# A change to a kernel

A Trainium2 kernel in raw Bass. Each change is traced through the code before it is run; then its result is given, and at the end why.

## The kernel

This version passes the check below. Parts that the changes do not touch are left out, as marked.

~~~python
import math
from contextlib import ExitStack
import numpy as np
import concourse.bass as bass
from concourse import mybir
F32 = mybir.dt.float32
F32R = mybir.dt.float32r
ACT = mybir.ActivationFunctionType
ALU = mybir.AluOpType
AX = mybir.AxisListType
B, C, L = 32, 32, 512
P = 128
R = P // C
T = L // R
G = 4
NGROUP = B // G
TOK = B * C
# ... lines 18 to 23 stand in the diff
CONV_EPS = 1e-8
HD, NH, NKV = 128, 32, 8
GQ = NH // NKV
MASKED = -1e30
R0_SCALE = 1.0 / float(np.sqrt(HD))
# ... lines 29 to 44 left out
FFN_BANK = (4, 5, 6, 7, 0, 1, 2, 3)
# ... lines 46 to 70 left out
    return np.repeat(np.eye(R, dtype=np.float32), C, 0)
# ... lines 72 to 74 left out
NE, RANK, TOPK = 8, 16, 2
NGATE = 32
# ... lines 77 to 84 left out
def yarn_tables():
# ... lines 86 to 88 left out
    low = max(math.floor(corr_dim(32.0)), 0)
    high = min(math.ceil(corr_dim(1.0)), dim - 1)
# ... lines 91 to 116 left out
def build(nc, a, out):
    ctx = ExitStack()
    with ctx:
        place = {}
        def sb(name, shape):
            at = place[name] = -(-nc.sbuf_base // 32) * 32
# ... lines 123 to 125 left out
        def rounded(name, shape, where, skip=0):
            return nc.alloc_sbuf_tensor_at(name, shape, F32R, offset=place[where] + 4 * skip)
        def sem(name):
            return ctx.enter_context(nc.semaphore(name))
        ps = ctx.enter_context(nc.psum_tensor("ps", [P, 8, 512], F32))
# ... lines 131 to 144 left out
        fresh = sb("fresh", [P, B, R, C])
# ... lines 146 to 156 left out
        ARENA = 18496
        arena = sb("arena", [P, ARENA])
# ... lines 159 to 161 left out
            def take(self, *shape, parts=P):
                n = int(np.prod(shape))
                v = arena[0:parts, self.at:self.at + n]
                self.at += n
                assert self.at <= ARENA, self.at
                if len(shape) == 1:
                    return v
                names = "abcd"[:len(shape)]
                return v.rearrange(f"p ({' '.join(names)}) -> p {' '.join(names)}", **dict(zip(names, shape)))
# ... lines 171 to 173 left out
            def take(self, *shape):
                n = int(np.prod(shape))
                v = spare[:, self.at:self.at + n]
                self.at += n
                assert self.at <= NSPARE, self.at
                names = "abcd"[:len(shape)]
                return v.rearrange(f"p ({' '.join(names)}) -> p {' '.join(names)}", **dict(zip(names, shape)))
# ... lines 181 to 185 left out
        sp1.at = sp0.at
# ... lines 187 to 191 left out
        sp2.at = sp0.at
        late = sp2.take(4, TOK)
        sp3 = Spare()
        sp3.at = sp0.at
# ... lines 196 to 205 left out
        setup.at = 2048
# ... lines 207 to 218 left out
        warm = setup.take(1)
        att0 = Region()
        rot = att0.take(2, 2, HALF)
# ... lines 222 to 230 stand in the diff
        stat = att0.take(2, 2, 16)
        ffn = Region()
        ffn.at = 2048
        nat = ffn.take(NTILE, NAT0)
        gate_a = ffn.take(NTILE, NGATE)
        gate_b = ffn.take(NTILE, NGATE)
        gate_p = ffn.take(NTILE, NE, NGATE)
        vote = ffn.take(8, NTILE, NE)
        both = ffn.take(NTILE, 2, NE)
        col = ffn.take(8, NTILE)
        count = ffn.take(2, 2 * NE)
# ... lines 242 to 261 left out
        spot = acts[:, 2 * 16 * C:2 * 16 * C + 2 * HALF].rearrange("p (n t) -> p n t", n=2)
        assert 2 * 16 * C + 2 * HALF <= 2 * NACT
        rot_ring = [rot1[:, 0], rot1[:, 1], spot]
        att1b = Region()
        att1b.at = att1.at - GQ * TOK
        wo1 = [att1b.take(GQ, R * P), att1b.take(GQ, R * P),
               rot1.rearrange("p a n t -> p (a n t)").rearrange("p (g n) -> p g n", g=GQ)]
        probs1_t = fresh[:, :, :, :].rearrange("p b r c -> p (b r c)").rearrange(
            "p (a g j q) -> p a g j q", a=NTILE, g=GQ, j=G)
        made = fresh[:, :, :, :].rearrange("p b r c -> p (b r c)")
        w_nope = made[:, 0:2048].rearrange("p (a b) -> p a b", a=16)
        w_kb = made[:, 2048:3072].rearrange("p (a b) -> p a b", a=16)
        w_v = made[:, 3072:4096].rearrange("p (a b) -> p a b", a=NH)
# ... lines 275 to 280 stand in the diff
        s_stream = [sem(f"stream_pair{i}_loaded") for i in range(NGROUP // 2)]
        s_const = sem("constants_made")
        s_style = sem("style_product_done")
# ... lines 284 to 300 left out
        s_zero = sem("zeros_made")
# ... lines 302 to 304 left out
        s_wlo = sem("l0_weights_split")
# ... lines 306 to 308 left out
        s_rot = sem("l0_rotary_products_done")
        s_rope = sem("l0_rotary_sum_done")
        s_v = sem("l0_values_copied")
        s_score = sem("l0_scores_done")
        s_pull = sem("scores_turned")
# ... lines 314 to 318 left out
        s_prob = sem("probabilities_ready")
        s_pt = sem("probabilities_turned")
        s_pv = sem("l0_pv_done")
        s_hhi = sem("l0_heads_rounded")
        s_head = sem("l0_heads_split")
        s_proj = sem("l0_projection_done")
        s_fresh = sem("l0_fresh_added")
# ... lines 326 to 369 left out
        def done(net, per):
            return net * per
        block = ctx.enter_context(nc.Block())
        def tokens_of(g):
            return xt[:, :, g * P:(g + 1) * P].rearrange("t r (b c) -> t b r c", b=G)
        def tokens_hi(g):
            return xt_hi[:, :, g * P:(g + 1) * P].rearrange("t r (b c) -> t b r c", b=G)
        def tokens_lo(g):
            return xt_lo[:, g, :, :].rearrange("t r (b c) -> t b r c", b=G)
        def turned(p):
            return ps[:, TURN[p], :].rearrange("t (b r c) -> t b r c", b=G, r=R)
        def part(i):
            return 2 * i - 1 if i else 0
        def part_o(i):
# ... lines 384 to 391 stand in the diff
                acc = wblk[:, net, b:b + n, :]
                t = tmp[:, 0:n * C].rearrange("p (n c) -> p n c", c=C)
                for k in range(TAPS):
# ... lines 395 to 397 left out
                    if k:
                        last = eng.tensor_tensor(acc, acc, t, ALU.add)
# ... lines 400 to 405 left out
        def _(sp):
# ... lines 407 to 415 left out
            for i in range(NGROUP // 2):
                pair = slice(2 * i * G, 2 * (i + 1) * G)
                sp.dma_start(stream[:, pair, :], a["x"][:, pair, :]).then_inc(s_stream[i], 16)
# ... lines 419 to 422 left out
            def load_qkv(i):
                sp.wait_ge(s_wlo, R * part(i))
# ... lines 425 to 430 left out
            for i in range(NKV):
                sp.wait_ge(s_wlo, R * part_o(i))
                sp.dma_start(stage1[:, 0:GQ * R * P], a["w_o"][i].rearrange("d g r t -> d (g r t)"))\
# ... lines 434 to 440 left out
            sp.dma_start(f0_main, a["f0_main"]).then_inc(s_fw[0], 16)
            sp.dma_start(f0_out, a["f0_out"]).then_inc(s_fw[0], 16)
            sp.dma_start(f0_rows[:, 0, :], a["f0_rows"]).then_inc(s_fw[0], 16)
# ... lines 444 to 450 stand in the diff
            sp.dma_start(a1_in, a["a1_in"]).then_inc(s1_w, 16)
            sp.dma_start(wq1[:, :, 0:ROT], a["a1_pe"]).then_inc(s1_w, 16)
            sp.dma_start(a1_ln[:, 0, :], a["a1_ln"]).then_inc(s1_w, 16)
# ... lines 454 to 468 left out
            for i in range(NGROUP // 2):
                pair = slice(2 * i * G, 2 * (i + 1) * G)
                sp.wait_ge(s_added[3], 2 * i + 2)
                sp.dma_start(out[:, pair, :], stream[:, pair, :]).then_inc(s_out, 16)
# ... lines 473 to 475 left out
        def _(pe):
# ... lines 477 to 488 left out
            def conv_stack(net, between):
# ... lines 490 to 509 left out
                for i in range(NGROUP // 2):
# ... lines 511 to 546 left out
                    for p in range(2):
# ... lines 548 to 553 left out
                        for j in range(G):
                            last = pe.transpose(ps[:, TURN[p], j * P:(j + 1) * P], act4[:, p, j, :], ident[:, :])
                        last.then_inc(s_turn, 1)
# ... lines 557 to 570 stand in the diff
                            if k == 0:
                                pe.wait_ge(s_wlo, R * part(i) + r + 1)
# ... lines 573 to 634 stand in the diff
                    for p in range(2):
                        pe.wait_ge(s_xt[p], NGROUP // 4)
                    keys_queries(0, range(2))
                conv_stack(0, first_keys)
                keys_queries(0, range(2, 1 + GQ))
                for p in range(2):
# ... lines 641 to 667 stand in the diff
                net = 2 * n + 1
                def token_products(m):
                    if m == 0:
# ... lines 671 to 679 left out
                for m in range(1, NTILE):
                    token_products(m)
                def main(k):
                    half, r_out = k // 4, k % 4
# ... lines 684 to 686 left out
                def lora(k):
                    half, r_out = k // 4, k % 4
# ... lines 689 to 711 left out
            def attention1():
                def project(m):
                    if m == 0:
                        pe.wait_ge(s1_w, 80)
                    pe.wait_ge(s_xt[m % 2], done(2, 4) + m // 2 + 1)
                    o = ps[:, m // 2, (m % 2) * 256:(m % 2) * 256 + QA + QK1]
                    for r in range(R):
                        last = pe.matmul(o, xt[:, r, m * P:(m + 1) * P], a1_in[:, r, :],
                                         start=(r == 0), stop=(r == R - 1))
                    if m % 2:
                        last.then_inc(s1_nat, 1)
# ... lines 723 to 758 left out
                def queries(i, tiles):
                    for k in tiles:
                        if k >= 4 or i:
                            pe.wait_ge(s1_rot, 8 * i + k - 3)
                        g, half = k // 2, k % 2
                        pe.matmul(ps[0:QK1, (0, 1, 2, 7)[k % 4], :], wq1[:, GQ * i + g, :],
                                  qa_t[:, half * HALF:(half + 1) * HALF], start=True, stop=True).then_inc(s1_q, 1)
                def scores(i):
                    pe.wait_ge(s1_rope, 8 * (i + 1))
                    for t in range(2):
                        if i:
                            pe.wait_ge(s_pull, SOFT0 + 2 * (i - 1) + t + 1)
                        for m in range(4):
                            for j in range(G):
                                b = (4 * t + m) * G + j
                                last = pe.matmul(ps[32 * j:32 * j + 32, 3 + t, m * P:(m + 1) * P],
                                                 keys_t[0:QK1, b * C:(b + 1) * C],
                                                 q1[i % 2][0:QK1, :, b * C:(b + 1) * C], start=True, stop=True)
                        last.then_inc(s_score, 1)
                def pv(i):
                    for half in range(2):
                        pe.wait_ge(s1_place, 2 * i + half + 1)
                        if i:
                            pe.wait_ge(s1_head, 2 * i + half - 1)
                        for m in range(4):
                            q = 4 * half + m
                            for g in range(GQ):
                                last = pe.matmul(ps[32 * g:32 * g + 32, 5 + half, m * P:(m + 1) * P],
                                                 values1[:, q, :], probs1_t[:, q, g, :, :].rearrange("k j q -> k (j q)"),
                                                 start=True, stop=True)
                        last.then_inc(s1_pv, 1)
# ... lines 790 to 807 left out
                for n in range(8):
                    half, r_out = n // 4, n % 4
                    for i in range(8):
                        last = pe.matmul(ps[:, FFN_BANK[n], :], wcomb[:, i, r_out, :],
                                         latent(i)[:, half * HALF:(half + 1) * HALF], start=(i == 0), stop=(i == 7))
                    last.then_inc(s1_out, 1)
            def turn_back(stage, half_ready, all_ready):
                for g in range(NGROUP):
                    for what, count in {0: half_ready, NGROUP // 2: all_ready}.get(g, ()):
                        pe.wait_ge(what, count)
                    if g >= 2:
                        pe.wait_ge(s_added[stage], g - 1)
                    for j in range(G):
                        last = pe.transpose(ps[:, TURN[g % 2], j * P:(j + 1) * P],
# ... lines 822 to 828 stand in the diff
            turn_back(2, ((s1_oact, 2), (s1_odve, 2)), ((s1_oact, 4), (s1_odve, 4)))
            ffn(1)
            turn_back(3, ((s_fact[1], 2), (s_fdve[1], 2)), ((s_fact[1], 4), (s_fdve[1], 4)))
        @block.scalar
        def _(act):
# ... lines 834 to 840 left out
            def conv_stack(net):
                act.wait_ge(s_scales, 1 if net == 0 else 2)
                for i in range(NGROUP // 2):
                    for layer, p in CONV_STEPS:
# ... lines 845 to 848 left out
                        bank = ps[:, WIDE[p][0] if wide else NARROW[p], :]
                        dst = [act1[:, p], act2[:, p, 0], act3[:, p, 0], act4[:, p]][layer]
                        off = 0 if layer == 3 else 1
                        act.wait_ge(s_conv[layer], done(net, 16) + 2 * g + 1 if wide else done(net, 8) + g + 1)
                        for j in range(G):
                            b = g * G + j
                            bias = cbias[:, net, 3:4] if layer == 3 else mid_bias[:, net, layer, b:b + 1]
                            last = act.activation(dst[:, j, off:off + T], bank[:, j * T:(j + 1) * T],
# ... lines 857 to 860 left out
                    if net:
                        act.activation(tokens_of(g), turned(0), ACT.Copy).then_inc(s_xt[0], 1)
                    else:
                        act.activation(tokens_hi(g), turned(0), ACT.Copy).then_inc(s_xhi, 1)
                        for r in ((0, 1), (2, 3), (), ())[i]:
# ... lines 866 to 878 stand in the diff
                    act.wait_ge(s_qkv, 10 * i)
                    act.wait_ge(s_vt, 4 * ((i - 1) // 2) + 4)
                    n = wcols(i)
                    stage = stage1.rearrange("p (r n) -> p r n", r=R)
                    for r in range(R):
                        act.activation(w_hi[:, r, 0:n], stage[:, r, 0:n], ACT.Copy).then_inc(s_whi, 1)
# ... lines 885 to 911 stand in the diff
                width = (NAT0, NAT1)[n]
                for q in range(4):
                    act.wait_ge(s_nat[n], q + 1)
                    act.activation(nat[:, 2 * q:2 * q + 2, 0:width],
                                   ps[:, q, :].rearrange("p (a b) -> p a b", a=2)[:, :, 0:width],
                                   ACT.Copy).then_inc(s_natc[n], 1)
# ... lines 918 to 929 left out
                for k in range(0, 8, 2):
                    half, r_out = k // 4, k % 4
# ... lines 932 to 936 left out
            def attention1():
                def copy_projection(q):
                    act.wait_ge(s1_nat, q + 1)
                    act.activation(nat1[:, 2 * q:2 * q + 2, :],
                                   ps[:, q, :].rearrange("p (a b) -> p a b", a=2)[:, :, 0:QA + QK1],
                                   ACT.Copy).then_inc(s1_natc, 1)
                def copy_query_weights(q):
                    act.wait_ge(s1_wq, q + 1)
                    act.activation(wq1[:, 16 * q:16 * q + 16, ROT:QK1],
                                   ps[:, 4 + q, :].rearrange("p (h l) -> p h l", l=LAT), ACT.Copy).then_inc(s1_wqc, 1)
# ... lines 947 to 980 left out
                def exponentials(i):
                    for t in range(2):
                        if t == 0:
                            act.wait_ge(s_shift, SOFT0 + i + 1)
                        else:
                            act.wait_ge(s1_shift, i + 1)
                        x = probs1[:, t, :, :].rearrange("p a b -> p (a b)")
                        act.activation(x, x, ACT.Exp, scale=R1_SCALE).then_inc(s_exp, 1)
# ... lines 989 to 997 left out
                def heads_out(i):
                    for half in range(2):
                        act.wait_ge(s1_pv, 2 * i + half + 1)
                        act.activation(latent(i)[:, half * HALF:(half + 1) * HALF], ps[:, 5 + half, :],
                                       ACT.Copy).then_inc(s1_head, 1)
# ... lines 1003 to 1014 left out
                for k in range(0, 8, 2):
                    half, r_out = k // 4, k % 4
                    act.wait_ge(s1_out, k + 1)
                    act.activation(fresh[:, half * 16:half * 16 + 16, r_out, :],
                                   ps[:, FFN_BANK[k], :].rearrange("p (b c) -> p b c", c=C),
                                   ACT.Copy).then_inc(s1_oact, 1)
# ... lines 1021 to 1029 left out
        def _(dve):
# ... lines 1031 to 1051 left out
            for layer in range(LAYER):
                rows = slice(C * layer, C * layer + C)
                last = dve.tensor_tensor(ssq[rows, :, layer, :], s4[rows, :, layer, :], s4[rows, :, layer, :], ALU.mult)
            last.then_inc(s_sq, 1)
            def scales(ns):
# ... lines 1057 to 1063 left out
                for k in range(3):
                    src = s4 if k == 1 else d4
# ... lines 1066 to 1077 left out
            def conv_stack(net):
                for i in range(NGROUP // 2):
                    for layer, p in CONV_STEPS:
# ... lines 1081 to 1084 left out
                        bank = ps[:, WIDE[p][1] if wide else NARROW[p], :]
                        dst = [act1[:, p], act2[:, p, 1], act3[:, p, 1], act4[:, p]][layer]
# ... lines 1087 to 1104 left out
                    if net:
                        dve.tensor_copy(tokens_of(g), turned(1)).then_inc(s_xt[1], 1)
# ... lines 1107 to 1111 left out
                    dve.tensor_tensor(tokens_lo(g - 1), turned(0), tokens_hi(g - 1).bitcast(F32), ALU.subtract)\
                        .then_inc(s_xt[0], 1)
            def soft_pull(i, n0, probs):
                for t in range(2):
                    dve.wait_ge(s_score, n0 + 2 * i + t + 1)
                    dve.transpose(probs[:, t, :, :].rearrange("p a b -> p (a b)"), ps[:, 3 + t, :])\
                        .then_inc(s_pull, 1)
            def soft_max(i, n0, probs, stat):
                for t in range(2):
                    dve.wait_ge(s_masked, n0 + 2 * i + t + 1)
                    dve.tensor_reduce(stat[:, t, 0, :], probs[:, t, :, :], AX.X, ALU.max).then_inc(s_max, 1)
            def soft_sum(i, n0, probs, stat):
                for t in range(2):
# ... lines 1125 to 1140 stand in the diff
                def rotate(i, k):
                    dve.wait_ge(s_qkv, 10 * i + k + 1)
# ... lines 1143 to 1149 stand in the diff
                        src, dst = slice(64 * h, 64 * h + 64), slice(64 - 64 * h, 128 - 64 * h)
# ... lines 1151 to 1197 stand in the diff
                    x = stream[:, g * G:(g + 1) * G, :]
                    dve.tensor_tensor(x, ps[:, TURN[g % 2], :].rearrange("p (b t) -> p b t", t=T), x, ALU.add)\
                        .then_inc(s_added[stage], 1)
            def over(x, shape):
                return x.unsqueeze(len(shape) - 1).broadcast_to(shape)
            def choose(v, first, second, m1, m2, key, top):
                shape = [P, NTILE, NE]
                rank = rank_const[:, :].unsqueeze(1).broadcast_to(shape)
                for src, hot, most in ((v, first, m1), (key, second, m2)):
                    ch.link(dve.tensor_reduce(most, src, AX.X, ALU.max))
                    ch.link(dve.tensor_tensor(hot, src, over(most, shape), ALU.is_equal))
# ... lines 1209 to 1213 left out
            def gate0():
                row = lambda k, n: f0_rows[:, 0, k:k + n]
                tiles = [P, NTILE, NGATE]
# ... lines 1217 to 1225 left out
                dve.tensor_reduce(col[:, 1, :], gate_b, AX.X, ALU.add).then_inc(s_gate[0], 1)
# ... lines 1227 to 1241 left out
                dve.tensor_tensor(col[:, 4, :], col[:, 3, :], col[:, 2, :], ALU.subtract).then_inc(s_both, 1)
# ... lines 1243 to 1261 left out
            def gate1():
# ... lines 1263 to 1266 left out
                dve.tensor_tensor(p, nat[:, :, 0:NE], over(col[:, 0, :], shape), ALU.subtract).then_inc(s_gate[1], 1)
# ... lines 1268 to 1279 left out
            def ffn(n):
                (gate0, gate1)[n]()
                for k in range(1, 8, 2):
                    half, r_out = k // 4, k % 4
                    dve.wait_ge(s_ffn[n], k + 1)
                    dst = fresh[:, half * 16:half * 16 + 16, r_out, :]
                    src = ps[:, FFN_BANK[k], :].rearrange("p (b c) -> p b c", c=C)
# ... lines 1287 to 1291 left out
            def attention1():
# ... lines 1293 to 1300 left out
                dve.tensor_reduce(rms[:, 1, :], t1[:, :, 0:LAT], AX.X, ALU.add).then_inc(s1_sq, 1)
# ... lines 1302 to 1311 left out
                dve.tensor_tensor(q, q, over(rms[:, 2, :], [P, NTILE, QA]), ALU.mult).then_inc(s1_qn, 1)
# ... lines 1313 to 1316 left out
                def rotate(i, k):
# ... lines 1318 to 1325 left out
                    dve.tensor_tensor(y[0:ROT, 1], y[0:ROT, 1], rope1c[0:ROT, 1, :].unsqueeze(1)
                                      .broadcast_to([ROT, HALF // C, C]), ALU.mult).then_inc(s1_rot, 1)
# ... lines 1328 to 1332 left out
                def turn_flat(i):
                    for t in range(2):
                        dve.wait_ge(s_prob, SOFT0 + 2 * i + t + 1)
# ... lines 1336 to 1341 left out
                for i in range(8):
# ... lines 1343 to 1345 left out
                    for k in range(8):
                        if i + 2 < 8:
                            rotate(i + 2, k)
                        if k == 1:
                            soft_max(i, SOFT0, probs1, stat1)
                            dve.wait_ge(s_max, SOFT0 + 2 * i + 2)
                            dve.tensor_tensor(probs1[:, 1], probs1[:, 1], stat1[:, 1, 0, :].unsqueeze(2)
                                              .broadcast_to([P, 16, C]), ALU.subtract).then_inc(s1_shift, 1)
# ... lines 1354 to 1357 left out
                for k in range(1, 8, 2):
                    half, r_out = k // 4, k % 4
# ... lines 1360 to 1365 left out
            dve.wait_ge(s_wlo, R * 2 * NKV)
# ... lines 1367 to 1374 left out
            dve.wait_ge(s_score, SOFT0 + 16)
# ... lines 1376 to 1382 left out
        def _(pool):
            ch = Chain(pool, pool_steps)
            pool.memset(fresh[:, :, :, :], 0.0).then_inc(s_zero, 1)
# ... lines 1386 to 1388 left out
            def split_qkv(i):
                n = wcols(i)
                src = stage if i else stage0
                for r in range(R):
                    pool.wait_ge(s_whi, R * part(i) + r + 1)
                    pool.tensor_tensor(w_lo[:, r, 0:n], src[:, r, 0:n], w_hi[:, r, 0:n].bitcast(F32),
                                       ALU.subtract).then_inc(s_wlo, 1)
# ... lines 1396 to 1414 left out
            def soft_mask(i, n0, probs):
                for t in range(2):
                    pool.wait_ge(s_pull, n0 + 2 * i + t + 1)
                    pool.tensor_tensor(probs[:, t], probs[:, t], causal[:, :].unsqueeze(1)
                                       .broadcast_to([P, 16, C]), ALU.add).then_inc(s_masked, 1)
            def soft_shift(i, n0, probs, stat, tiles=(0, 1)):
                for t in tiles:
                    pool.wait_ge(s_max, n0 + 2 * i + t + 1)
                    pool.tensor_tensor(probs[:, t], probs[:, t], stat[:, t, 0, :].unsqueeze(2)
                                       .broadcast_to([P, 16, C]), ALU.subtract).then_inc(s_shift, 1)
            def soft_scale(i, n0, probs, stat):
                for t in range(2):
                    pool.wait_ge(s_recip, n0 + 2 * i + t + 1)
                    pool.tensor_tensor(probs[:, t], probs[:, t], stat[:, t, 1, :].unsqueeze(2)
                                       .broadcast_to([P, 16, C]), ALU.mult).then_inc(s_prob, 1)
            def attention1():
                pool.wait_ge(s1_wcc, 8)
                pool.wait_ge(s1_wqc, 2)
                pool.memset(made, 0.0).then_inc(s1_zero, 1)
                pool.wait_ge(s1_zero, 1)
                def rope_add(i, k):
                    n = 8 * i + k
                    pool.wait_ge(s1_rot, n + 1)
                    if i >= 2 and k == 0:
                        pool.wait_ge(s_score, SOFT0 + 2 * (i - 1))
                    pool.tensor_tensor(q1[i % 2][0:QK1, k // 2, (k % 2) * HALF:(k % 2 + 1) * HALF],
                                       rot_ring[n % 3][0:QK1, 0, :], rot_ring[n % 3][0:QK1, 1, :],
                                       ALU.add).then_inc(s1_rope, 1)
# ... lines 1443 to 1453 left out
            def attention0():
                def rope_add(i, k):
                    n = 10 * i + k
                    pool.wait_ge(s_rot, n + 1)
                    if i and k == 0:
                        pool.wait_ge(s_score, 2 * i)
                    chunk, half = k % (1 + GQ), k // (1 + GQ)
                    pool.tensor_tensor(qk[:, chunk, half * HALF:(half + 1) * HALF], rot[:, k % 2, 0, :],
                                       rot[:, k % 2, 1, :], ALU.add).then_inc(s_rope, 1)
                def split_o(i):
                    for g in range(GQ):
                        pool.wait_ge(s_whi, R * part_o(i) + g + 1)
                        pool.tensor_tensor(wo_lo[:, g, :, :].rearrange("d r t -> d (r t)"),
# ... lines 1467 to 1487 stand in the diff
            attention0()
            conv_stack(1)
            conv_stack(2)
            attention1()
            conv_stack(3)
def lay_out(inp):
# ... lines 1494 to 1520 left out
    def rows(*vs):
# ... lines 1522 to 1566 left out
~~~

## The check

Each version is built for the chip and then run in the instruction-level simulator with its race detector on. The run must end, and the outputs must be finite and agree with the reference within bounds. A version can fail by a data race, a semaphore race, a deadlock, NaN or inf, wrong values, a read of memory that it has not written, or a refusal by the build. The simulator fills memory that was never written with NaN and refuses most reads of bytes that still belong to an earlier tile. The race detector takes semaphore waits and drains, with what follows from them, as order. Queue order serves between TensorE's matmuls and transposes, except in the row-tile case below; on another engine it does not order a compute instruction's write after an earlier compute instruction's read, whatever the distance. It also counts as data races, when nothing orders them, two engines on one PSUM bank and 32-partition quadrant, reads included; two matmuls from different row tiles of one tiling mode into one bank and quadrant; and two Pool instructions in which different Q7 cores both read or both write the same 16 partitions, the cores being counted from each operand's start partition. A wait on an engine's compute instruction covers its earlier compute instructions. Most reads of SBUF or PSUM bytes last written under another tensor's name are refused, padding included.

## Change 1, to the kernel above

~~~diff
--- before.py
+++ after.py
@@ -18,6 +18,7 @@
 NTILE = TOK // P
 HALF = 512
 NHALF = TOK // HALF
+QUART = HALF // 2
 NET, LAYER, TAPS = 4, 4, 3
 STYLE = 64
 CONV_SCALE = 1.0 / float(np.sqrt(C * TAPS ** 2))
@@ -222,9 +223,9 @@
         qk = att0.take(1 + GQ, TOK)
         vals = att0.take(2, NTILE, HD)
         probs = att0.take(2, 16, C)
-        probs_t = att0.take(NTILE, GQ, G, C)
-        h_hi = rounded("h_hi", [P, GQ, HALF], "arena", att0.at)
-        h_lo = rounded("h_lo", [P, GQ, HALF], "arena", att0.at + GQ * HALF)
+        probs_t = att0.take(NTILE, GQ, C)
+        h_hi = rounded("h_hi", [P, 2, GQ, QUART], "arena", att0.at)
+        h_lo = rounded("h_lo", [P, 2, GQ, QUART], "arena", att0.at + GQ * HALF)
         assert setup.at <= att0.at
         stage0 = att0.take(R, WPART)
         att0.take(2 * GQ * HALF - R * WPART)
@@ -275,6 +276,7 @@
         WIDE = [[0, 1], [2, 3]]
         NARROW = [4, 5]
         TURN = [6, 7]
+        HEADS = 4
         s_mod = sem("modulation_loaded")
         s_taps = sem("taps_loaded")
         s_setup = sem("setup_loaded")
@@ -384,8 +386,33 @@
             return min(2 * i + 2, 2 * NKV - 1)
         def wcols(i):
             return WPART if i % 2 == 0 else 5 * HD
+        ring_at, ring_left = {}, []
+        def ring_tile(name, left, count):
+            ring_at[name] = len(ring_left) % 3
+            ring_left.append((left, count))
+        for k in range(10):
+            ring_tile(("kq", 0, k), s_rot, k + 1)
+        for v in range(4):
+            ring_tile(("v", 0, v), s_v, v + 1)
+        for i in range(NKV):
+            if i + 1 < NKV:
+                for k in range(10):
+                    ring_tile(("kq", i + 1, k), s_rot, 10 * (i + 1) + k + 1)
+            for n in range(8):
+                ring_tile(("o", i, n), s_fresh, 16 * i + n + 1)
+            if i % 2 and i + 1 < NKV:
+                for v in range(4):
+                    ring_tile(("v", i + 1, v), s_v, 2 * (i + 1) + v + 1)
+            for n in range(8, 16):
+                ring_tile(("o", i, n), s_fresh, 16 * i + n + 1)
         def latent(i):
             return xt[:, i, :] if i < R else late[:, i - R, :]
+        def heads_of(quart, pair, low=False):
+            h = (h_lo if low else h_hi)[:, quart % 2].rearrange("d g (m j q) -> d j (g m) q", m=2, j=G)
+            banks = slice(HEADS + 2 * pair, HEADS + 2 * pair + 2)
+            cols = slice(quart % 2 * QUART, (quart % 2 + 1) * QUART)
+            return (h[:, 2 * pair:2 * pair + 2],
+                    ps[:, banks, cols].rearrange("d j (a q) -> d j a q", q=C))
         def conv_blocks(eng, ch, tmp, net, layers, ready):
             for layer in layers:
                 n, b = NBLK[layer], BLK0[layer]
@@ -444,7 +471,7 @@
             sp.dma_start(f1_in, a["f1_in"]).then_inc(s_fw[1], 16)
             sp.dma_start(f1_out, a["f1_out"]).then_inc(s_fw[1], 16)
             sp.dma_start(f1_bias[:, 0, :], a["f1_bias"]).then_inc(s_fw[1], 16)
-            sp.wait_ge(s_proj, 8 * NKV)
+            sp.wait_ge(s_proj, 16 * NKV)
             sp.dma_start(f1_main, a["f1_main"]).then_inc(s_fw[1], 16)
             sp.wait_ge(s_fact[0], 4)
             sp.wait_ge(s_fdve[0], 4)
@@ -557,14 +584,17 @@
                         if g + 2 < NGROUP:
                             first(i + 1, p)
             def attention0():
+                ring_n = [0]
+                def ring(name):
+                    n = ring_n[0]
+                    ring_n[0] = n + 1
+                    if n >= 3:
+                        left, count = ring_left[n - 3]
+                        pe.wait_ge(left, count)
+                    return ring_at[name]
                 def keys_queries(i, tiles):
                     for k in tiles:
-                        if k < 3 and i >= 2:
-                            pe.wait_ge(s_fresh, 8 * (i - 2) + (7, 8, 8)[k])
-                        if k < 3 and i == 1:
-                            pe.wait_ge(s_v, (4, 4, 4)[k])
-                        if k >= 3:
-                            pe.wait_ge(s_rot, 10 * i + k - 2)
+                        bank = ring(("kq", i, k))
                         chunk, half = k % (1 + GQ), k // (1 + GQ)
                         cols = slice(chunk * HD, (chunk + 1) * HD)
                         for r in range(R):
@@ -573,62 +603,62 @@
                             x_hi = xt_hi[:, r, half * HALF:(half + 1) * HALF]
                             x_lo = xt_lo[:, half * G:(half + 1) * G, r, :]
                             for n, (w, x) in enumerate(((w_hi, x_hi), (w_hi, x_lo), (w_lo, x_hi))):
-                                last = pe.matmul(ps[:, k % 3, :], w[:, r, cols], x,
+                                last = pe.matmul(ps[:, bank, :], w[:, r, cols], x,
                                                  start=(r == 0 and n == 0), stop=(r == R - 1 and n == 2))
                         last.then_inc(s_qkv, 1)
                 def values(i):
                     for v in range(4):
-                        if v < 3 and i:
-                            pe.wait_ge(s_fresh, 8 * (i - 1) + 2 + v)
-                        if v < 3 and i == 0:
-                            pe.wait_ge(s_rot, (9, 10, 8)[v])
-                        if v == 3:
-                            pe.wait_ge(s_v, 2 * i + 1)
+                        bank = ring(("v", i, v))
                         for m in range(2):
                             tile = 2 * v + m
                             for r in range(R):
                                 x_hi = xt_hi[:, r, tile * P:(tile + 1) * P]
                                 x_lo = xt_lo[:, tile, r, :]
                                 for n, (x, w) in enumerate(((x_hi, w_hi), (x_hi, w_lo), (x_lo, w_hi))):
-                                    last = pe.matmul(ps[:, (2, 0, 1, 2)[v], m * 2 * HD:(m + 1) * 2 * HD], x,
+                                    last = pe.matmul(ps[:, bank, m * 2 * HD:(m + 1) * 2 * HD], x,
                                                      w[:, r, 5 * HD:7 * HD],
                                                      start=(r == 0 and n == 0), stop=(r == R - 1 and n == 2))
                         last.then_inc(s_vt, 1)
-                def scores(i, t):
+                def scores(i):
                     pe.wait_ge(s_rope, 10 * (i + 1))
                     if i:
-                        pe.wait_ge(s_pull, 2 * (i - 1) + t + 1)
-                    for m in range(4):
+                        pe.wait_ge(s_head, 8 * (i - 1) + 4)
+                    for t in range(2):
+                        for m in range(4):
+                            for j in range(G):
+                                b = (4 * t + m) * G + j
+                                last = pe.matmul(ps[32 * j:32 * j + 32, 3 + t, m * P:(m + 1) * P],
+                                                 qk[:, 0, b * C:(b + 1) * C], qk[:, 1:1 + GQ, b * C:(b + 1) * C],
+                                                 start=True, stop=True)
+                        last.then_inc(s_score, 1)
+                def pv(i, half):
+                    pe.wait_ge(s_v, 4 * (i // 2) + 4)
+                    pe.wait_ge(s_pt, 2 * i + half + 1)
+                    if half:
+                        pe.wait_ge(s_head, 8 * i + 4)
+                        if i + 1 < NKV:
+                            pe.wait_ge(s_pull, 2 * (i + 2))
+                    elif i:
+                        pe.wait_ge(s_head, 8 * i)
+                    for q in range(4 * half, 4 * half + 4):
+                        x, m = q % 4 // 2, q % 2
                         for j in range(G):
-                            b = (4 * t + m) * G + j
-                            last = pe.matmul(ps[32 * j:32 * j + 32, 3 + t, m * P:(m + 1) * P],
-                                             qk[:, 0, b * C:(b + 1) * C], qk[:, 1:1 + GQ, b * C:(b + 1) * C],
+                            rows = slice(32 * j, 32 * j + 32)
+                            o = ps[:, HEADS + j, x * QUART:(x + 1) * QUART].rearrange("d (g m q) -> d g m q", g=GQ, m=2)
+                            last = pe.matmul(o[:, :, m, :], vals[rows, i % 2, q, :], probs_t[rows, q, :, :],
                                              start=True, stop=True)
-                    last.then_inc(s_score, 1)
-                def pv(i, tiles):
-                    pe.wait_ge(s_v, 4 * (i // 2) + 4)
-                    for q in tiles:
-                        if q % 4 == 0:
-                            pe.wait_ge(s_pt, 2 * i + q // 4 + 1)
-                        if i or q >= 2:
-                            pe.wait_ge(s_head, 8 * i + q - 1)
-                        pe.matmul(ps[:, 5 + q % 2, :], vals[:, i % 2, q, :],
-                                  probs_t[:, q, :, :, :].rearrange("k g j q -> k (g j q)"),
-                                  start=True, stop=True).then_inc(s_pv, 1)
-                def project(i, half):
-                    pe.wait_ge(s_wlo, R * (part_o(i) + 1))
-                    pe.wait_ge(s_head, 8 * i + 4 * half + 4)
-                    for r in range(R):
-                        n = 4 * half + r
-                        if i or half:
-                            pe.wait_ge(s_fresh, 8 * i + n - 3)
-                        if half == 0 and r and i + 1 < NKV:
-                            pe.wait_ge(s_rot, 10 * (i + 1) + (9, 10, 8)[r - 1])
-                        if half and r and i % 2 and i + 1 < NKV:
-                            pe.wait_ge(s_v, 2 * (i + 1) + (4, 2, 3)[r - 1])
+                    last.then_inc(s_pv, 1)
+                def project(i, tiles):
+                    for n in tiles:
+                        quart, r = n // 4, n % 4
+                        if n == 0:
+                            pe.wait_ge(s_wlo, R * (part_o(i) + 1))
+                        if r == 0:
+                            pe.wait_ge(s_head, 8 * i + 2 * quart + 2)
+                        bank = ring(("o", i, n))
                         for g in range(GQ):
                             for m, (w, x) in enumerate(((wo_hi, h_hi), (wo_hi, h_lo), (wo_lo, h_hi))):
-                                last = pe.matmul(ps[:, (7, 2, 0, 1)[r], :], w[:, g, r, :], x[:, g, :],
+                                last = pe.matmul(ps[:, bank, 0:QUART], w[:, g, r, :], x[:, quart % 2, g, :],
                                                  start=(g == 0 and m == 0), stop=(g == GQ - 1 and m == 2))
                         last.then_inc(s_proj, 1)
                 def first_keys():
@@ -641,27 +671,22 @@
                     pe.wait_ge(s_xt[p], NGROUP // 2)
                 keys_queries(0, range(1 + GQ, 2 * (1 + GQ)))
                 values(0)
-                scores(0, 0)
-                scores(0, 1)
+                scores(0)
                 for i in range(NKV):
                     if i + 1 < NKV:
                         keys_queries(i + 1, range(8))
-                    pv(i, range(2))
+                    pv(i, 0)
                     if i + 1 < NKV:
-                        keys_queries(i + 1, range(8, 9))
-                    pv(i, range(2, 4))
+                        keys_queries(i + 1, range(8, 10))
+                    project(i, range(4))
                     if i + 1 < NKV:
-                        keys_queries(i + 1, range(9, 10))
-                    project(i, 0)
-                    pv(i, range(4, 6))
-                    if i + 1 < NKV:
-                        scores(i + 1, 0)
-                    pv(i, range(6, 8))
-                    if i + 1 < NKV:
-                        scores(i + 1, 1)
+                        scores(i + 1)
+                    project(i, range(4, 6))
+                    pv(i, 1)
+                    project(i, range(6, 8))
                     if i % 2 and i + 1 < NKV:
                         values(i + 1)
-                    project(i, 1)
+                    project(i, range(8, 16))
             def ffn(n):
                 w_in, width, lora_at = ((f0_in, NAT0, NGATE), (f1_in, NAT1, NE))[n]
                 w_main, w_out = ((f0_main, f0_out), (f1_main, f1_out))[n]
@@ -822,7 +847,7 @@
                                             fresh[:, g * G + j, :, :].rearrange("t r c -> t (r c)"), ident[:, :])
                     last.then_inc(s_back[stage], 1)
             attention0()
-            turn_back(0, ((s_fresh, 8 * NKV - 3),), ((s_fresh, 8 * NKV),))
+            turn_back(0, ((s_fresh, 16 * NKV - 8),), ((s_fresh, 16 * NKV),))
             ffn(0)
             turn_back(1, ((s_fact[0], 2), (s_fdve[0], 2)), ((s_fact[0], 4), (s_fdve[0], 4)))
             attention1()
@@ -866,13 +891,13 @@
                             act.wait_ge(s_wst, 16)
                             act.activation(w_hi[:, r, :], stage0[:, r, :], ACT.Copy).then_inc(s_whi, 1)
             def attention0():
-                def values(i):
-                    for v in range(4):
+                def values(i, tiles):
+                    for v in tiles:
                         act.wait_ge(s_vt, 2 * i + v + 1)
                         if i:
-                            act.wait_ge(s_pv, 8 * i)
+                            act.wait_ge(s_pv, 2 * i)
                         act.activation(vals[:, :, 2 * v:2 * v + 2, :],
-                                       ps[:, (2, 0, 1, 2)[v], :].rearrange("p (m h d) -> p h m d", m=2, h=2),
+                                       ps[:, ring_at["v", i, v], :].rearrange("p (m h d) -> p h m d", m=2, h=2),
                                        ACT.Copy).then_inc(s_v, 1)
                 def round_qkv(i):
                     act.wait_ge(s_wst, 16 * (part(i) + 1))
@@ -885,27 +910,39 @@
                 def round_o(i):
                     act.wait_ge(s_wst, 16 * (part_o(i) + 1))
                     if i:
-                        act.wait_ge(s_proj, 8 * i)
+                        act.wait_ge(s_proj, 16 * i)
                     for g in range(GQ):
                         act.activation(wo_hi[:, g, :, :].rearrange("d r t -> d (r t)"),
                                        stage1[:, g * R * P:(g + 1) * R * P], ACT.Copy).then_inc(s_whi, 1)
-                values(0)
-                round_qkv(1)
-                for i in range(NKV):
+                def exponentials(i):
                     for t in range(2):
                         act.wait_ge(s_shift, 2 * i + t + 1)
                         x = probs[:, t, :, :].rearrange("p a b -> p (a b)")
                         act.activation(x, x, ACT.Exp, scale=R0_SCALE).then_inc(s_exp, 1)
+                def round_heads(i, quart):
+                    act.wait_ge(s_pv, 2 * i + quart // 2 + 1)
+                    if i or quart >= 2:
+                        act.wait_ge(s_proj, 16 * i + 4 * quart - 4)
+                    for pair in range(2):
+                        if quart % 2:
+                            act.wait_ge(s_head, 8 * i + 2 * quart + pair - 1)
+                        dst, src = heads_of(quart, pair)
+                        act.activation(dst, src, ACT.Copy).then_inc(s_hhi, 1)
+                values(0, range(4))
+                round_qkv(1)
+                exponentials(0)
+                for i in range(NKV):
                     round_o(i)
-                    for q in range(NTILE):
-                        act.wait_ge(s_pv, 8 * i + q + 1)
-                        if q % 4 == 0 and (i or q):
-                            act.wait_ge(s_proj, 8 * i + q)
-                        act.activation(h_hi[:, :, (q % 4) * P:(q % 4 + 1) * P],
-                                       ps[:, 5 + q % 2, :].rearrange("d (g n) -> d g n", g=GQ),
-                                       ACT.Copy).then_inc(s_hhi, 1)
+                    round_heads(i, 0)
+                    round_heads(i, 1)
+                    round_heads(i, 2)
                     if i % 2 and i + 1 < NKV:
-                        values(i + 1)
+                        values(i + 1, range(2))
+                    if i + 1 < NKV:
+                        exponentials(i + 1)
+                    if i % 2 and i + 1 < NKV:
+                        values(i + 1, range(2, 4))
+                    round_heads(i, 3)
                     if i + 2 < NKV:
                         round_qkv(i + 2)
             def ffn(n):
@@ -1125,16 +1162,6 @@
                     dve.wait_ge(s_exp, n0 + 2 * i + t + 1)
                     ch.link(dve.tensor_reduce(stat[:, t, 1, :], probs[:, t, :, :], AX.X, ALU.add))
                     dve.reciprocal(stat[:, t, 1, :], stat[:, t, 1, :]).then_inc(s_recip, 1)
-            def soft_turn(i, n0, probs, turned, used, per):
-                for t in range(2):
-                    dve.wait_ge(s_prob, n0 + 2 * i + t + 1)
-                    if i:
-                        dve.wait_ge(used, per * i)
-                    for j in range(G):
-                        q = slice(32 * j, 32 * j + 32)
-                        last = dve.transpose(turned[q, 4 * t:4 * t + 4, :, j, :].rearrange("p a g q -> p (a g) q"),
-                                             probs[q, t, :, :])
-                    last.then_inc(s_pt, 1)
             def attention0():
                 cos = rope0[:, 0, :]
                 sin = rope0[:, 1, :]
@@ -1143,7 +1170,7 @@
                     n = 10 * i + k
                     if n >= 2:
                         dve.wait_ge(s_rope, n - 1)
-                    x = ps[:, k % 3, :].rearrange("p (b s) -> p b s", s=C)
+                    x = ps[:, ring_at["kq", i, k], :].rearrange("p (b s) -> p b s", s=C)
                     y = rot[:, k % 2, :, :].rearrange("p a (b s) -> p a b s", s=C)
                     dve.tensor_tensor(y[:, 0], x, cos.unsqueeze(1).broadcast_to([P, HALF // C, C]), ALU.mult)
                     for h in range(2):
@@ -1151,47 +1178,57 @@
                         last = dve.tensor_tensor(y[dst, 1], x[src],
                                                  sin[src].unsqueeze(1).broadcast_to([64, HALF // C, C]), ALU.mult)
                     last.then_inc(s_rot, 1)
-                def split_heads(i, tiles):
-                    for q in tiles:
-                        dve.wait_ge(s_hhi, 8 * i + q + 1)
-                        cols = slice((q % 4) * P, (q % 4 + 1) * P)
-                        dve.tensor_tensor(h_lo[:, :, cols], ps[:, 5 + q % 2, :].rearrange("d (g n) -> d g n", g=GQ),
-                                          h_hi[:, :, cols].bitcast(F32), ALU.subtract).then_inc(s_head, 1)
+                def split_heads(i, quart):
+                    for pair in range(2):
+                        dve.wait_ge(s_hhi, 8 * i + 2 * quart + pair + 1)
+                        high, made = heads_of(quart, pair)
+                        low, _ = heads_of(quart, pair, True)
+                        dve.tensor_tensor(low, made, high.bitcast(F32), ALU.subtract).then_inc(s_head, 1)
                 def add_projection(i, tiles):
                     for n in tiles:
-                        half, r = n // 4, n % 4
-                        dve.wait_ge(s_proj, 8 * i + n + 1)
-                        dst = fresh[:, half * 16:half * 16 + 16, r, :]
-                        dve.tensor_tensor(dst, ps[:, (7, 2, 0, 1)[r], :].rearrange("p (b c) -> p b c", c=C), dst,
-                                          ALU.add).then_inc(s_fresh, 1)
+                        quart, r = n // 4, n % 4
+                        dve.wait_ge(s_proj, 16 * i + n + 1)
+                        dst = fresh[:, quart * 8:quart * 8 + 8, r, :]
+                        src = ps[:, ring_at["o", i, n], 0:QUART].rearrange("p (b c) -> p b c", c=C)
+                        dve.tensor_tensor(dst, src, dst, ALU.add).then_inc(s_fresh, 1)
+                def soft_dense(i):
+                    for t in range(2):
+                        dve.wait_ge(s_prob, 2 * i + t + 1)
+                        if i:
+                            dve.wait_ge(s_pv, 2 * i)
+                        dve.transpose(probs_t[:, 4 * t:4 * t + 4, :, :].rearrange("p a g q -> p (a g q)"),
+                                      probs[:, t, :, :].rearrange("p a b -> p (a b)")).then_inc(s_pt, 1)
                 for k in range(10):
                     rotate(0, k)
-                dve.wait_ge(s_zero, 2)
+                dve.wait_ge(s_zero, 1)
                 soft_pull(0, 0, probs)
                 for i in range(NKV):
                     for k in range(10):
                         if i + 1 < NKV:
                             rotate(i + 1, k)
-                        if k == 0 and i + 1 < NKV:
-                            soft_max(i, 0, probs, stat)
-                        if k == 2 and i + 1 < NKV:
-                            soft_sum(i, 0, probs, stat)
-                        if k == 5 and i + 1 < NKV:
-                            soft_turn(i, 0, probs, probs_t, s_pv, 8)
-                        if k in (6, 7):
-                            split_heads(i, range(2 * k - 12, 2 * k - 10))
+                        if i == 0 and k == 0:
+                            soft_max(0, 0, probs, stat)
+                        if i == 0 and k == 2:
+                            soft_sum(0, 0, probs, stat)
+                        if i == 0 and k == 5:
+                            soft_dense(0)
+                        if k == 8:
+                            split_heads(i, 0)
+                            split_heads(i, 1)
                     add_projection(i, range(4))
-                    split_heads(i, range(4, 8))
                     if i + 1 < NKV:
                         soft_pull(i + 1, 0, probs)
-                    for n in range(4, 8):
-                        add_projection(i, (n,))
-                        if i == NKV - 2 and n == 4:
-                            soft_max(i + 1, 0, probs, stat)
-                        if i == NKV - 2 and n == 5:
-                            soft_sum(i + 1, 0, probs, stat)
-                        if i == NKV - 2 and n == 6:
-                            soft_turn(i + 1, 0, probs, probs_t, s_pv, 8)
+                    add_projection(i, range(4, 6))
+                    if i + 1 < NKV:
+                        soft_max(i + 1, 0, probs, stat)
+                    split_heads(i, 2)
+                    add_projection(i, range(6, 8))
+                    if i + 1 < NKV:
+                        soft_sum(i + 1, 0, probs, stat)
+                    split_heads(i, 3)
+                    if i + 1 < NKV:
+                        soft_dense(i + 1)
+                    add_projection(i, range(8, 16))
             def add_back(stage):
                 for g in range(NGROUP):
                     dve.wait_ge(s_back[stage], g + 1)
@@ -1467,21 +1504,24 @@
                                            stage1[:, g * R * P:(g + 1) * R * P],
                                            wo_hi[:, g, :, :].rearrange("d r t -> d (r t)").bitcast(F32),
                                            ALU.subtract).then_inc(s_wlo, 1)
-                pool.memset(probs_t[:, :, :, :, :], 0.0).then_inc(s_zero, 1)
                 for k in range(10):
                     rope_add(0, k)
                 split_qkv(1)
+                soft_mask(0, 0, probs)
                 for i in range(NKV):
-                    soft_mask(i, 0, probs)
                     for k in range(10):
                         if i + 1 < NKV:
                             rope_add(i + 1, k)
-                        if k == 0:
-                            soft_shift(i, 0, probs, stat)
-                        if k == 3:
-                            soft_scale(i, 0, probs, stat)
+                        if i == 0 and k == 0:
+                            soft_shift(0, 0, probs, stat)
+                        if i == 0 and k == 3:
+                            soft_scale(0, 0, probs, stat)
                         if k == 5:
                             split_o(i)
+                    if i + 1 < NKV:
+                        soft_mask(i + 1, 0, probs)
+                        soft_shift(i + 1, 0, probs, stat)
+                        soft_scale(i + 1, 0, probs, stat)
                     if i + 2 < NKV:
                         split_qkv(i + 2)
             conv_stack(0)
~~~

### Trace

1. Hunks in order.
- `QUART = 256`.
- `probs_t` shrinks from 4096 to 1024 words; `h_hi`/`h_lo` become [P, 2, GQ, QUART] and move down 3072 words.
- `HEADS = 4` (banks 4..7).
- `ring_at`/`ring_left` form a table for banks 0..2; `heads_of` is added.
- SP's `s_proj` wait becomes 16*NKV.
- PE: `ring`, `keys_queries`, `values`, `scores`, row-tiled `pv`, `project` in 16 tiles, a new loop, and new `turn_back` counts.
- ACT: `values(i, tiles)`, `round_o`, `exponentials`, `round_heads`.
- DVE: `soft_turn` leaves; `split_heads` and `add_projection` are rewritten and `soft_dense` is added; `s_zero` waits for 1.
- Pool: the `probs_t` memset leaves, and mask/shift/scale move to the end of the trip.

2. Arena. 2048 (rot) + 5120 (qk) + 2048 (vals) + 1024 (probs) + 1024 gives `att0.at` = 11264, against 14336 before. The rest is 4096 + 64, ending at 15424, under 18496. `assert setup.at <= att0.at` must hold at 11264; its terms are left out, so it stays a residual risk. `stage0` still has its bytes above setup. ACT's first `h_hi` write follows `s_pv`, behind PE's `s_wlo` waits, which cover Pool's reads of `stage0`.

3. Does the ring table match PE's order? Table: kq 10, v 4, then per trip kq 10, o 0..7, v 4 on odd trips, o 8..15. PE: kq 0..7, pv, kq 8..9, o 0..3, scores, o 4..5, pv, o 6..7, values, o 8..15. The order is the same. Values(0) take n=10..13, banks 1,2,0,1, waiting for `s_rot` 8, 9, 10 and `s_v` 1. kq(1,0) is n=14, bank 2, waiting for `s_v` 2, the copy of tile 11. For i=1, v counts are 2*2+v+1 = 5..8, matching ACT's second set. Counts 16i+n+1 match DVE's adds. Readers use the same `ring_at`.

4. Layout. Pulled scores give probs[32j+q, t, (m g), k]. `soft_dense` transposes 32x32 blocks into [32j+k, (m g), q], exactly `probs_t[:, 4t+m, g, q]`. It writes all 1024 words, so the removed memset leaves nothing unwritten. `vals[rows, i%2, q]` has the same batch's tokens on rows 32j. Output columns are x*256 + (g m q). `heads_of` reads (g m) q and writes g, m, j, q; g stride 256 equals 2 times m stride 128, so the merge is expressible. Tile 2*quart+m, batch j, token q matches `fresh[:, quart*8:quart*8+8]`. The split has three free dims, as does the passing `tokens_lo` operation.

5. Are two row tiles in one bank? In `pv`, K=32 at partition 32j writes only bank 4+j, so each bank sees one row tile. The Trainium skill, on tensor-engine packing, places row tiles at 0/32/64/96 by operand start, so 96 is legal. Each pv matmul has start and stop, so clearing bits elsewhere in its bank harms no open accumulation.

6. Bank 4 is shared by scores t=1 and heads. `scores(i+1)` waits for `s_head` 8i+4, when quarters 0 and 1 are split. `pv(i,1)` waits for `s_pull` 2(i+2), both pulls done. `pv(i+1,0)` waits for `s_head` 8i+8. For i=0, `s_pt` 1 follows both pulls on DVE. The bank is handed over cleanly.

7. ACT against DVE in head banks: the PSUM page of the Trainium skill counts read-read on one bank and quadrant as a collision. Quarter 1 pair 0 waits for `s_head` 8i+1, pair 1 for 8i+2; quarter 3 for 8i+5 and 8i+6. Quarter 2 follows `s_pv` 2i+2, behind `s_head` 8i+4. Concurrent pairs use banks 4,5 against 6,7. No overlap remains.

8. Reuse of `h_hi`: quarter q waits for `s_proj` 16i+4q-4; q=2, i=0 gives 4, the projections of quarter 0. q=0, i=1 gives 12, quarter 2 of trip 0. The DVE low write follows `s_hhi`, inheriting that wait.

9. Does DVE's `soft_pull(i+1)` overwrite probs[:,1] unordered after its own `soft_dense(i)` read? The `s_pt` 2i+2 wait on PE comes after scores(i+1). But scores(i+1) waits for `s_head` 8i+4, and those splits come later on DVE than `soft_dense(i)`; that wait covers the earlier read. `probs_t` rewriting waits for `s_pv` 2(i+1). `vals` rewriting waits for `s_pv` 2(i+1). `qk` rewriting retains `s_score`. `stat` rewriting follows `s_masked` from Pool, whose earlier shift and scale are covered.

10. Deadlock, trip 0: PE does kq(1,0..7); DVE reaches `soft_dense(0)` after rotate(1,5), releasing pv(0,0). PE then issues kq(1,8), which DVE rotates before the splits. ACT rounds quarters 0 and 1; o0..3 run. Pool completes rope 9, scores(1) run, DVE pulls, pv(0,1) starts. ACT rounds quarter 2 before exponentials, while Pool masks and shifts.

11. Trip 1 with values(2): v0, v1, v2 need fresh o5, o6, o7. DVE adds o6 and o7 after `split_heads(1,2)`, which ACT has already supplied, and before `soft_sum`. ACT copies v0 and v1, then exponentials, then v2 and v3. o8 waits for v1, o9 for v2, o11 for fresh o8, which follows split 3 and `soft_dense(2)`; quarter 3 needs `s_proj` 16+8 only. `round_qkv(3)` needs `s_vt` 8, reached. No cycle.

12. Last trip: no scores or rotations; pv(7,1) skips the pull wait, splits 0..3 still run, `s_fresh` reaches 128. `turn_back(0)` needs 120 for batches 0..15, which is tiles 0..7 of i=7, correct. It writes banks 6 and 7 after PE's `s_head` 64. Repeated `fresh` updates are ordered through ring wait and `s_proj`.

13. `s_zero` 1 covers the `fresh` memset. Waits elsewhere on `s_pv` or `s_zero` in left-out lines cannot be judged. Forecast: a pass. The riskiest new access is the score/head sharing of bank 4, closed by `pe.wait_ge(s_pull, 2 * (i + 2))` with the `s_head` waits. The unseen setup size is the main doubt.

Verdict before the run: it passes the check (chance of passing: 80 in 100).

### Result

The version passed the check. It also gave the right result on a Trainium2 chip.

## Why change 1 passed

A near version failed with a data race:

~~~text
PsumBankConflict: PSUM bank conflict (core 0): DVE READ(ps) and the earlier Activation READ(ps) both use PSUM bank 4, partitions 0-31, and nothing orders them: the earlier instruction is Activation instruction #124 and engine DVE is only synchronized with Activation instructions through #122.
Prior Instruction I-6234 : ACT Activation wait:S[l0_pv_done]>=1 out=[dt.float32r@h_hi_55_set+1024:[[2048, 128], [32, 2], [128, 8], [1, 32]]] in=[dt.float32@ps_set+2304:[[4096, 128], [512, 2], [1, 256]], 0, 1, 0] func=ActivationFunctionType.Copy  update:S[l0_heads_rounded]++1
[cut]
~~~

From that version to this one:

~~~diff
--- before.py
+++ after.py
@@ -925,4 +925,6 @@
                         act.wait_ge(s_proj, 16 * i + 4 * quart - 4)
                     for pair in range(2):
+                        if quart % 2:
+                            act.wait_ge(s_head, 8 * i + 2 * quart + pair - 1)
                         dst, src = heads_of(quart, pair)
                         act.activation(dst, src, ACT.Copy).then_inc(s_hhi, 1)
~~~

The easiest place to break was the two engines reading the same head banks. `pv` now writes bank 4+j for batch j, and both quarters of a half sit in the same four banks at columns 0 and 256. ACT reads a pair of banks in `round_heads`, then DVE reads the same pair again in `split_heads`. After quarter 0, ACT goes straight on to quarter 1, whose `s_pv` target is the same. `act.wait_ge(s_head, 8 * i + 2 * quart + pair - 1)` holds each odd-quarter pair until DVE has split that pair of the even quarter: targets 1 and 2, then 5 and 6, in trip 0.

The near version lacks exactly that wait. Its message names ACT input `ps_set+2304`, which is 4*512+256: bank 4, quarter 1, pair 0. DVE is synchronized only through #122 and the conflicting read is #124, which fits quarter 0 pair 0 (likely #122) and quarter 1 pair 0, two instructions apart. The rule that read against read collides comes from the check text and the Trainium skill's PSUM page. Even quarters need no such wait: `pv` waits for `s_head` 8i+4 or 8i before it refills the banks, and ACT waits for `s_pv`.

The trace in hindsight. Step 7 decided it: it recounted the targets 8i+1, 8i+2, 8i+5 and 8i+6 and matched them to banks 4,5 against 6,7. Step 13 ranked the score and head sharing of bank 4 as the riskiest access; the near run shows that the ACT and DVE reads closed in step 7 were at least as exposed. Step 2 rested on left-out lines for `assert setup.at <= att0.at`; the passing build settles that it holds at 11264. Step 13's doubt about unseen waits on `s_pv` and `s_zero` is settled for this version by the pass in the simulator and the right result on the chip.

To carry over. Disjoint columns and read-only access do not prevent the conflict.
